# Batch reduction of the key-value products: pair combination moved from TensorE to VectorE ahead of the token sum, with the closing order of output additions rearranged

A Trainium2 kernel in raw Bass, reviewed for correctness before it was run.

## The reference

~~~python
import numpy as np
import jax
import jax.numpy as jnp
def _softmax(x, axis=-1):
    return jax.nn.softmax(x, axis=axis)
def _gelu(x):
    return jax.nn.gelu(x, approximate=True)
def _silu(x):
    return jax.nn.silu(x)
def _sigmoid(x):
    return jax.nn.sigmoid(x)
def _layernorm(x, axis=-1, eps=1e-05):
    m = jnp.mean(x, axis=axis, keepdims=True)
    v = jnp.var(x, axis=axis, keepdims=True)
    return (x - m) / jnp.sqrt(v + eps)
def _scatter_add(tgt, idx, src, axis=0):
    return tgt.at[idx].add(src)
def _segment_sum(src, seg, n):
    return jax.ops.segment_sum(src, seg, n)
kernel_name = 'mk_prb_d1_jaxref_r8_0ba156'
def setup_inputs(seed: int=0):
    np.random.seed(seed)
    _w = jnp.asarray
    def _L0_attn_setup():
        import jax, jax.numpy as jnp
        import numpy as np
        B, S, D = (4, 512, 256)
        IDENTITY_WEIGHT = 0.5
        ROT_DIM = D // 2
        def _layernorm(x, gamma, beta, eps=1e-05):
            mu = jnp.mean(x, axis=-1, keepdims=True)
            var = jnp.var(x, axis=-1, keepdims=True)
            return (x - mu) * jax.lax.rsqrt(var + eps) * gamma + beta
        def _rotary(t, rot_dim, theta=10000.0):
            seq = t.shape[-2]
            inv_freq = 1.0 / theta ** (jnp.arange(0, rot_dim, 2, dtype=jnp.float32) / rot_dim)
            freqs = jnp.arange(seq, dtype=jnp.float32)[:, None] * inv_freq[None, :]
            freqs = jnp.repeat(freqs, 2, axis=-1)
            cos, sin = (jnp.cos(freqs), jnp.sin(freqs))
            t_rot, t_pass = (t[..., :rot_dim], t[..., rot_dim:])
            x1, x2 = (t_rot[..., 0::2], t_rot[..., 1::2])
            rot_half = jnp.stack([-x2, x1], axis=-1).reshape(t_rot.shape)
            return jnp.concatenate([t_rot * cos + rot_half * sin, t_pass], axis=-1)
        def _cos_sim(x):
            return x / jnp.linalg.norm(x, axis=-1, keepdims=True)
        key = jax.random.key(seed)
        ks = jax.random.split(key, 3)
        scale = 0.02
        return {'X': jax.random.normal(ks[0], (B, S, D), jnp.float32), 'W_in': jax.random.normal(ks[1], (D, 3 * D), jnp.float32) * scale, 'b_in': jnp.zeros((3 * D,), jnp.float32), 'W_out': jax.random.normal(ks[2], (D, D), jnp.float32) * scale, 'b_out': jnp.zeros((D,), jnp.float32), 'gamma': jnp.ones((D,), jnp.float32), 'beta': jnp.zeros((D,), jnp.float32)}
    _L0_attn_in = _L0_attn_setup()
    def _L0_ffn_setup():
        import jax, jax.numpy as jnp
        import numpy as np
        B, S, H = (1, 256, 256)
        E, K, I = (16, 4, 176)
        IS = 352
        CAP = 128
        key = jax.random.key(seed)
        ks = jax.random.split(key, 8)
        sc = 0.02
        return {'hidden_states': jax.random.normal(ks[0], (B, S, H), jnp.float32), 'gate_w': jax.random.normal(ks[1], (E, H), jnp.float32) * sc, 'w_gate': jax.random.normal(ks[2], (E, H, I), jnp.float32) * sc, 'w_up': jax.random.normal(ks[3], (E, H, I), jnp.float32) * sc, 'w_down': jax.random.normal(ks[4], (E, I, H), jnp.float32) * sc, 'sw_gate': jax.random.normal(ks[5], (H, IS), jnp.float32) * sc, 'sw_up': jax.random.normal(ks[6], (H, IS), jnp.float32) * sc, 'sw_down': jax.random.normal(ks[7], (IS, H), jnp.float32) * sc}
    _L0_ffn_in = _L0_ffn_setup()
    _d = {'L0_attn_X': _L0_attn_in['X'], 'L0_attn_W_in': _L0_attn_in['W_in'], 'L0_attn_b_in': _L0_attn_in['b_in'], 'L0_attn_W_out': _L0_attn_in['W_out'], 'L0_attn_b_out': _L0_attn_in['b_out'], 'L0_attn_gamma': _L0_attn_in['gamma'], 'L0_attn_beta': _L0_attn_in['beta'], 'L0_ffn_gate_w': _L0_ffn_in['gate_w'], 'L0_ffn_w_gate': _L0_ffn_in['w_gate'], 'L0_ffn_w_up': _L0_ffn_in['w_up'], 'L0_ffn_w_down': _L0_ffn_in['w_down'], 'L0_ffn_sw_gate': _L0_ffn_in['sw_gate'], 'L0_ffn_sw_up': _L0_ffn_in['sw_up'], 'L0_ffn_sw_down': _L0_ffn_in['sw_down']}
    _x0 = _d['L0_attn_X']
    _d['L0_attn_X'] = jax.random.normal(jax.random.fold_in(jax.random.key(seed), 1), (2, 1024, 256), dtype=_x0.dtype)
    del _x0
    return _d
def reference(L0_attn_X, L0_attn_W_in, L0_attn_b_in, L0_attn_W_out, L0_attn_b_out, L0_attn_gamma, L0_attn_beta, L0_ffn_gate_w, L0_ffn_w_gate, L0_ffn_w_up, L0_ffn_w_down, L0_ffn_sw_gate, L0_ffn_sw_up, L0_ffn_sw_down):
    def _L0_attn_ref(X, W_in, b_in, W_out, b_out, gamma, beta):
        import jax, jax.numpy as jnp
        import numpy as np
        B, S, D = (4, 512, 256)
        IDENTITY_WEIGHT = 0.5
        ROT_DIM = D // 2
        def _layernorm(x, gamma, beta, eps=1e-05):
            mu = jnp.mean(x, axis=-1, keepdims=True)
            var = jnp.var(x, axis=-1, keepdims=True)
            return (x - mu) * jax.lax.rsqrt(var + eps) * gamma + beta
        def _rotary(t, rot_dim, theta=10000.0):
            seq = t.shape[-2]
            inv_freq = 1.0 / theta ** (jnp.arange(0, rot_dim, 2, dtype=jnp.float32) / rot_dim)
            freqs = jnp.arange(seq, dtype=jnp.float32)[:, None] * inv_freq[None, :]
            freqs = jnp.repeat(freqs, 2, axis=-1)
            cos, sin = (jnp.cos(freqs), jnp.sin(freqs))
            t_rot, t_pass = (t[..., :rot_dim], t[..., rot_dim:])
            x1, x2 = (t_rot[..., 0::2], t_rot[..., 1::2])
            rot_half = jnp.stack([-x2, x1], axis=-1).reshape(t_rot.shape)
            return jnp.concatenate([t_rot * cos + rot_half * sin, t_pass], axis=-1)
        def _cos_sim(x):
            return x / jnp.linalg.norm(x, axis=-1, keepdims=True)
        Xn = _layernorm(X, gamma, beta)
        QKV = Xn @ W_in + b_in
        Q, K, V = jnp.split(QKV, 3, axis=-1)
        K = _rotary(K, ROT_DIM)
        V = _rotary(V, ROT_DIM)
        A = jnp.sum(_cos_sim(K) * _cos_sim(V), axis=-2)
        A = (1.0 - IDENTITY_WEIGHT) * A + IDENTITY_WEIGHT
        Y = A[:, None, :] * Q
        Y = Y @ W_out + b_out
        return Y + X
    def _L0_ffn_ref(hidden_states, gate_w, w_gate, w_up, w_down, sw_gate, sw_up, sw_down):
        import jax, jax.numpy as jnp
        import numpy as np
        B, S, H = (1, 256, 256)
        E, K, I = (16, 4, 176)
        IS = 352
        CAP = 128
        b, s, h = hidden_states.shape
        x = hidden_states.reshape(-1, h)
        T = x.shape[0]
        scores = jax.nn.softmax(x @ gate_w.T, axis=-1)
        topk_w, topk_i = jax.lax.top_k(scores, K)
        topk_w = topk_w / (topk_w.sum(-1, keepdims=True) + 1e-20)
        flat_i = topk_i.reshape(-1)
        flat_w = topk_w.reshape(-1)
        order = jnp.argsort(flat_i)
        se = flat_i[order]
        counts = jax.ops.segment_sum(jnp.ones_like(flat_i), flat_i, num_segments=E)
        starts = jnp.cumsum(counts) - counts
        rank = jnp.arange(T * K) - starts[se]
        tok = order // K
        slot = jnp.where(rank < CAP, rank, CAP)
        buf = jnp.full((E, CAP + 1), T, dtype=jnp.int32).at[se, slot].set(tok)[:, :CAP]
        wbuf = jnp.zeros((E, CAP + 1), x.dtype).at[se, slot].set(flat_w[order])[:, :CAP]
        xpad = jnp.concatenate([x, jnp.zeros((1, h), x.dtype)], axis=0)
        xg = xpad[buf]
        gact = jax.nn.silu(jnp.einsum('ech,ehi->eci', xg, w_gate))
        mid = gact * jnp.einsum('ech,ehi->eci', xg, w_up)
        eout = jnp.einsum('eci,eih->ech', mid, w_down) * wbuf[..., None]
        y = jnp.zeros((T + 1, h), x.dtype).at[buf.reshape(-1)].add(eout.reshape(-1, h))[:T]
        shared = jax.nn.silu(x @ sw_gate) * (x @ sw_up) @ sw_down
        return (y + shared).reshape(b, s, h)
    x = L0_attn_X
    xn = _layernorm(x, axis=-1)
    x = x + _L0_attn_ref(xn, L0_attn_W_in, L0_attn_b_in, L0_attn_W_out, L0_attn_b_out, L0_attn_gamma, L0_attn_beta) + _L0_ffn_ref(xn, L0_ffn_gate_w, L0_ffn_w_gate, L0_ffn_w_up, L0_ffn_w_down, L0_ffn_sw_gate, L0_ffn_sw_up, L0_ffn_sw_down)
    return x
_drawn_inputs = setup_inputs
def setup_inputs(seed=0):
    import zlib
    import numpy as np
    out = dict(_drawn_inputs(seed))
    spreads = {'L0_attn_b_in': (0.0, 0.623),
     'L0_attn_b_out': (0.0, 0.518),
     'L0_attn_gamma': (1.0, 0.6),
     'L0_attn_beta': (0.0, 2.0)}
    factors = {'L0_ffn_gate_w': 8.0,
     'L0_ffn_w_gate': 8.0,
     'L0_ffn_w_up': 8.0,
     'L0_ffn_w_down': 8.0,
     'L0_ffn_sw_gate': 5.763,
     'L0_ffn_sw_up': 5.702,
     'L0_ffn_sw_down': 5.69}
    for name, (base, spread) in spreads.items():
        noise = np.random.default_rng([zlib.crc32(name.encode()), seed]).standard_normal(out[name].shape)
        drawn = base * np.exp(spread * noise) if base else spread * noise
        out[name] = jnp.asarray(drawn.astype(out[name].dtype))
    for name, factor in factors.items():
        out[name] = (out[name] * factor).astype(out[name].dtype)
    return out
~~~

## The kernel before

This version passed the check below.

Parts that the change does not touch are left out, as marked.

~~~python
from contextlib import ExitStack
import concourse.bass as bass
from concourse import mybir
P = 128
TOKENS, D, BATCH = 2048, 256, 2
TILES = TOKENS // P
G = 4
GROUPS = TILES // G
TILES_B = TILES // BATCH
DC = D // P
ROT = D // 2
HALF = ROT // 2
E, TOP, CAP = 16, 4, 128
I = 176
I2 = I - P
UP2 = 64
IP = 96
GU = 2 * P + UP2 + I2
VR = D + E
VRK = VR + D
IS = 352
SC = [P, P, IS - 2 * P]
ROW = D + E
SLOT_A, SLOT_B = 8, 16
EPS = 1e-5
WARM_UP = 5
XW = D + 2
INV, RSTD = 0, D + 1
RANK_OFF = 64 - 15 / 32
ROUND = 12582912.0
XG = 6
LOADS = ((0, 2), (2, 4), (4, 8), (8, 12), (12, 16))
ROOTS = ((0, 2), (2, 4), (4, 6), (6, 8), (8, 12), (12, 16))
KEY_STEPS = ((), (), (), (), (), (), (), (0,), (1,), (2,), (3,), (4,), (5,), (6,), (), (7,))
KEYS_IN = 8
CHOSEN, NO_LOGIT = -3e38, 3e38
FILL = (("S", 0, 2), ("D", 0, 0), ("D", 0, 1), ("S", 1, 0), ("S", 1, 1), ("S", 1, 2), ("D", 1, 0), ("D", 1, 1),
        ("S", 2, 0), ("S", 2, 1), None, ("S", 2, 2), ("D", 2, 0), ("D", 2, 1), ("S", 3, 0), ("S", 3, 1),
        ("S", 3, 2), ("D", 3, 0), ("D", 3, 1))
KEYS = ((), (0,), (1, 2), (3, 4), (5,), (6,), (7,), (8, 9), (10, 11), (12,), (13,), (14,), (15,), (), (), ())
SUMS = {9: 0, 14: 1}
M_BANK = (7, 4)
SQUARES = ("", "V4 V5 V6 V7", "K4 K5 K6 K7", "V8 V9 V10", "V11 K8 K9", "K10 K11", "V12 V13 V14", "V15 K12 K13", "K14 K15") + ("",) * 7
WEIGHTS = {1: 0, 3: 1, 6: 2, 9: 3}
MIX_BANK = (2, 3, 5, 1, 2, 3, 5, 1, 4, 0, 2, 3, 5, 1, 4, 0)
F32 = mybir.dt.float32
F32R = mybir.dt.float32r
F16 = mybir.dt.float16
BF16 = mybir.dt.bfloat16
I32 = mybir.dt.int32
U32 = mybir.dt.uint32
ALU = mybir.AluOpType
ACT = mybir.ActivationFunctionType
AX = mybir.AxisListType
C_ID = 0
C_C0 = C_ID + P
C_C2 = C_C0 + P
C_EXP = C_C2 + P
C_ASEL = C_EXP + E
C_TOK = C_ASEL + SLOT_A
C_SPARE = C_TOK + TILES
C_ALL = C_SPARE + 1
H_TRI = 0
H_ONE = H_TRI + P
H_EXP = H_ONE + P
H_IB = H_EXP + E
H_IA = H_IB + SLOT_B * E
H_OFF = H_IA + SLOT_A * E
H_ALL = H_OFF + 1
def layer(nc, x, w_in, bias, b_out, wq_t, w_out, gb, gam_row, bet_row, w_gu, w_dn, sw_gu, sw_last, sw_d, trig, consts, halfs, out):
    ctx = ExitStack()
    with ctx:
        def sb(name, shape, dt=F32):
            return ctx.enter_context(nc.sbuf_tensor(name, shape, dt))
        def sem(name):
            return ctx.enter_context(nc.semaphore(name))
        def sems(name, n):
            return [sem(f"{name}{i}") for i in range(n)]
        rows = nc.dram_tensor("rows", (TOKENS + CAP, ROW), F32, kind="Internal").ap()
        ysum = nc.dram_tensor("ysum", (TOKENS + CAP, D), F32, kind="Internal").ap()
# ... lines 81 to 98 left out
        x_all = sb("x_all", [P, TILES, D])
        k_all = yin = x_all
        xn_all = sb("xn_all", [P, TILES, XW])
        sh = xn_all[:, :, 1:D + 1]
        xt_all = sb("xt_all", [P, TILES, 2, DC, P], F32R)
        vr_all = sb("vr_all", [P, TILES, VR])
        st6, mv, rr, vv, nm = sb("st6", [P, G, 6]), sb("mv", [P, TILES, 2]), sb("rr", [P, TILES]), sb("vv", [P, TILES]), sb("nm", [P, TILES])
        pw, s2 = sb("pw", [P, TILES, 2]), sb("s2", [P, TILES])
        nrm, wprod, wtok = sb("nrm", [P, TILES, 2]), sb("wprod", [P, TILES]), sb("wtok", [P, TILES])
        junk = sb("junk", [P, 4, D], BF16)
        acc = sb("acc", [P, BATCH, 2 * D])
        zero = acc[:, :, :].rearrange("p b n -> p (b n)")[:, 0:ROW]
        cs, acol = sb("cs", [P, BATCH, 4]), sb("acol", [P, BATCH, DC])
        mx, left = sb("mx", [P, TILES, TOP + 8]), sb("left", [P, TILES, E])
        mask16 = sb("mask16", [P, TILES, E], F16)
        ex, em, wd = sb("ex", [P, TILES, E]), sb("em", [P, 2 * G, E]), sb("wd", [P, TILES, E])
        zsum, esum, einv = sb("zsum", [P, TILES]), sb("esum", [P, TILES]), sb("einv", [P, TILES])
        ra, rb = sb("ra", [P, G, E], F16), sb("rb", [P, G, E], F16)
        diag, tb = sb("diag", [P, SLOT_B, E]), sb("tb", [P, SLOT_B])
        spread = sb("spread", [P, SLOT_A, SLOT_B], F16)
        one_junk = sb("one_junk", [P, 1])
        slot_e, idx = sb("slot_e", [P, E]), sb("idx", [P, E], I32)
        xg, eo = sb("xg", [P, XG, ROW]), sb("eo", [P, G, D])
        xgt, sil, mid = sb("xgt", [P, 2, DC, P]), sb("sil", [P, 2, 2, P]), sb("mid", [P, 2, 2, P])
        smid_s = sb("smid_s", [P, 3, 2, G * P], F32R)
# ... lines 124 to 144 left out
        bank = [ctx.enter_context(nc.psum_tensor(f"bank{i}", [P, 512], F32)) for i in range(8)]
# ... lines 146 to 163 left out
        mx_done, left_done, mask_done, exs_done, exp_done = (
            sem(n) for n in ("mx_done", "left_done", "mask_done", "exs_done", "exp_done"))
        rank_done, ra_done, rb_done, hot_done, oat_done, oat_pool, table_done = (
            sem(n) for n in ("rank_done", "ra_done", "rb_done", "hot_done", "oat_done", "oat_pool", "table_done"))
        wd_chain, wd_done, tb_chain, spread_done, slot_done, idx_done = (
            sem(n) for n in ("wd_chain", "wd_done", "tb_chain", "spread_done", "slot_done", "idx_done"))
        xt_e, xgt_done, gu_done, silu_done, mid_done, d_done, eo_done, scat_done = (
            sem(n) for n in ("xt_e", "xgt_done", "gu_done", "silu_done", "mid_done", "d_done", "eo_done", "scat_done"))
        sh_done, sg_done, sm_done, hi_m, lo_m, dn_done, kept = (
            sem(n) for n in ("sh_done", "sg_done", "sm_done", "hi_m", "lo_m", "dn_done", "kept"))
        vsq_done, ksq_done, wp_done, w_done, prod_done, tab_done, acc_done = (
            sem(n) for n in ("vsq_done", "ksq_done", "wp_done", "w_done", "prod_done", "tab_done", "acc_done"))
        red_done, cs_done, comb_done, acol_done, aw_done, m_done, m_hi, m_lo = (
            sem(n) for n in ("red_done", "cs_done", "comb_done", "acol_done", "aw_done", "m_done", "m_hi", "m_lo"))
        s2_done, att_done, half_done, ot_pool, ot_dve = (
            sem(n) for n in ("s2_done", "att_done", "half_done", "ot_pool", "ot_dve"))
        y_in, out_sent = sems("y_in", GROUPS), sems("out_sent", 2 * GROUPS)
        x_v = x.rearrange("b (t p) d -> p (b t) d", p=P)
        x_rows = x.rearrange("b s d -> (b s) d")
        out_v = out.rearrange("b (t p) d -> p (b t) d", p=P)
        rows_v = rows.rearrange("(t p) d -> p t d", p=P)
        ysum_v = ysum.rearrange("(t p) d -> p t d", p=P)
        w_v = w_in.rearrange("(c p) n -> p c n", p=P)
        def unit_bank(n):
            return (6, 2)[n % 2] if n <= E else n - 11
        def load_of(t):
# ... lines 190 to 198 left out
        def _(sp):
# ... lines 200 to 217 left out
            load_x(3)
            sp.dma_start(cst[:, P:C_ALL], consts[:, P:C_ALL]).then_inc(cst_in, 16)
            sp.dma_start(hst[:, :], halfs).then_inc(cst_in, 16)
            load_x(4)
# ... lines 222 to 252 left out
            for e in range(G, E):
                sp.wait_ge(gu_done, e - G + 1)
                sp.wait_ge(d_done, e - G + 1)
                load_expert(e)
            sp.wait_ge(acc_done, TILES)
            sp.wait_ge(scat_done, 16 * E)
            for g in (2, 3, 0, 1):
                sp.dma_start(yin[:, g * G:(g + 1) * G, :], ysum_v[:, g * G:(g + 1) * G, :]).then_inc(y_in[g], 16)
            for t in range(0, 2 * G, 2):
                if t < G:
                    sp.wait_ge(ot_dve, 2)
                else:
                    sp.wait_ge(ot_pool, t + 2)
# ... lines 266 to 269 left out
        def _(pool):
# ... lines 271 to 275 left out
            pool.memset(one_row[:, :], 1.0).then_inc(ones_set, 1)
            pool.memset(one_col[:, :], 1.0).then_inc(ones_set, 1)
            pool.memset(mx[:, :, 0:TOP], NO_LOGIT).then_inc(ones_set, 1)
            pool.memset(expo[:, :, 0], 0.5).then_inc(ones_set, 1)
# ... lines 280 to 284 left out
            pool.memset(wdn[:, :, 1, :], 0.0).then_inc(tails_set, 1)
            pool.memset(acc[:, :, :].rearrange("p b n -> p (b n)")[:, ROW:], 0.0).then_inc(zero_set, 1)
            def spread_of(k):
                a, b = ROOTS[k]
                pool.wait_ge(rr_done, k + 1)
                nc.gpsimd.tensor_tensor(vv[:, a:b], mv[:, a:b, 1], rr[:, a:b], ALU.mult).then_inc(v2_pool, 1)
                nc.gpsimd.tensor_scalar(nm[:, a:b], mv[:, a:b, 0], -1.0, 0.0, ALU.mult, ALU.add).then_inc(v2_pool, 1)
                pool.wait_ge(v2_pool, 3 * k - 1)
                nc.gpsimd.tensor_scalar(pw[:, a:b, 0], vv[:, a:b], 1.0, EPS, ALU.mult, ALU.add).then_inc(v2_pool, 1)
                pool.wait_ge(v2_pool, 3 * k)
                nc.gpsimd.tensor_tensor(xn_all[:, a:b, INV:RSTD + 1:RSTD - INV], pw[:, a:b, :], expo[:, 0:b - a, :], ALU.pow).then_inc(pow_done, 1)
# ... lines 296 to 394 left out
        def _(act):
            act.dma_start(gb_cols[:, :], gb).then_inc(gb_in, 16)
            act.dma_start(bin_row, bias).then_inc(bias_in, 16)
            act.dma_start(cst[:, 0:P], consts[:, 0:P]).then_inc(id_in, 16)
            act.wait_ge(ones_set, 8)
            nc.scalar.activation(one_junk[:, :], one_col[:, :], ACT.Exp).then_inc(table_set, 1)
            def weights_hi(k, cs_, n, after):
                act.wait_ge(wf_done, after)
# ... lines 403 to 416 left out
            def tokens_of(g):
# ... lines 418 to 420 left out
                for j in range(G if g < 2 else 2):
                    t = G * g + j
                    nc.scalar.activation(oat[:, g % 2, j, :], oa[:, g % 2, j, :], ACT.Copy, scale=cst[:, C_TOK + t:C_TOK + t + 1]).then_inc(oat_done, 1)
            def exps(a, b):
                act.wait_ge(exs_done, b // G)
# ... lines 426 to 469 left out
            act.wait_ge(table_set, 1)
            nc.scalar.activation(one_junk[:, :], one_col[:, :], ACT.Silu).then_inc(table_set, 1)
            def shared(q, pair):
                g, c = q // 3, q % 3
# ... lines 474 to 496 left out
                nc.scalar.activation(sil[0:I2, k, 1, :], bank[k][0:I2, 2 * P:3 * P], ACT.Silu).then_inc(silu_done, 1)
            def weigh(e):
                j = e % G
                if e >= G:
                    act.wait_ge(scat_done, 16 * (e - G + 1))
                if e == 2:
                    act.wait_ge(bq_done, 1)
                if e == 3:
                    act.wait_ge(wq_done, 1)
                act.wait_ge(d_done, e + 1)
                nc.scalar.activation(eo[:, j, :], bank[5][:, 0:D], ACT.Copy, scale=xg[:, e % XG, D + e:D + e + 1]).then_inc(eo_done, 1)
            def scaled_out(b):
                act.wait_ge(acol_done, 2 * b + 2)
                act.wait_ge(mix_in, 32)
                for c in range(DC):
                    nc.scalar.activation(aw[:, b, c, :], wo[:, c, :], ACT.Copy, scale=acol[:, b, c:c + 1]).then_inc(aw_done, 1)
            def mix_hi(b):
                act.wait_ge(k_done, TILES)
                act.wait_ge(mb_done, b + 1)
                nc.scalar.activation(m_s[:, b, :, 0, :], bank[M_BANK[b]][:, :].rearrange("p (c n) -> p c n", c=DC), ACT.Copy).then_inc(m_hi, 1)
            evac(0)
            shared(0, 0)
            act.wait_ge(sw_in, 64)
            nc.scalar.activation(swd_s[:, 0:2, 0, :], swd[:, :, :], ACT.Copy).then_inc(swd_hi, 1)
            nc.scalar.activation(swd_s[0:SC[2], 2, 0, :], swd_2[0:SC[2], :], ACT.Copy).then_inc(swd_hi, 1)
# ... lines 522 to 556 left out
        def _(dve):
            def stats(a, b):
# ... lines 559 to 567 left out
                if b == ROOTS[k][1]:
                    a = ROOTS[k][0]
                    dve.wait_ge(ag_done, b)
                    nc.vector.tensor_scalar(pw[:, a:b, 1], mv[:, a:b, 1], EPS, None, ALU.add).then_inc(ve_done, 1)
                    dve.wait_ge(ve_done, k + 1)
                    nc.vector.reciprocal(rr[:, a:b], pw[:, a:b, 1]).then_inc(rr_done, 1)
            def first_tiles():
                a, b = ROOTS[0]
                dve.wait_ge(rr_done, 1)
                nc.vector.tensor_tensor(vv[:, a:b], mv[:, a:b, 1], rr[:, a:b], ALU.mult).then_inc(vv_done, 1)
                dve.wait_ge(vv_done, 1)
                nc.vector.tensor_scalar(pw[:, a:b, 0], vv[:, a:b], EPS, None, ALU.add).then_inc(v2_done, 1)
                dve.wait_ge(pow_done, 1)
                for t in range(a, b):
                    nc.vector.tensor_scalar(sh[:, t, :], x_all[:, t, :], mv[:, t, 0:1], xn_all[:, t, RSTD:RSTD + 1],
                                            ALU.subtract, ALU.mult).then_inc(first_done, 1)
            def lo_one(t):
                dve.wait_ge(hi_done, t + 1)
                nc.vector.tensor_tensor(xt_all[:, t, 1, :, :], bank[t][:, 0:D].rearrange("p (c n) -> p c n", c=DC),
                                        f(xt_all[:, t, 0, :, :]), ALU.subtract).then_inc(lo_done, 1)
            def lo_pair(u):
                dve.wait_ge(hi_done, u + 2)
                pair = slice(2 * u, 2 * u + 2)
                nc.vector.tensor_tensor(xt_all[:, pair, 1, :, :].rearrange("p t c n -> p t (c n)"),
                                        bank[(u + 1) % 2][:, :].rearrange("p (t n) -> p t n", t=2),
                                        f(xt_all[:, pair, 0, :, :]).rearrange("p t c n -> p t (c n)"), ALU.subtract).then_inc(lo_done, 1)
            def largest(t):
                dve.wait_ge(v_kept, t + 1)
# ... lines 596 to 602 left out
            def below_top(g):
                grp = slice(G * g, G * g + G)
                nc.vector.tensor_tensor(ex[:, grp, :], vr_all[:, grp, D:VR], mx[:, grp, TOP:TOP + 1].to_broadcast([P, G, E]), ALU.subtract).then_inc(exs_done, 1)
            def choose(g):
                grp = slice(G * g, G * g + G)
# ... lines 608 to 611 left out
            def one_hots(g):
# ... lines 613 to 615 left out
                if g:
                    dve.wait_ge(hot_done, 2 * g)
                nc.vector.tensor_scalar(ra[:, :, :], cols, ROUND, -ROUND, ALU.add, ALU.add).then_inc(ra_done, 1)
                dve.wait_ge(ra_done, g + 1)
                nc.vector.tensor_tensor(rb[:, :, :], cols, ra[:, :, :], ALU.subtract).then_inc(rb_done, 1)
                if g == 0:
                    dve.wait_ge(klo_done, 1)
# ... lines 623 to 656 left out
            def down_rest():
                dve.wait_ge(swd_hi, 2)
                nc.vector.tensor_tensor(swd_s[:, 0:2, 1, :], swd[:, :, :], f(swd_s[:, 0:2, 0, :]), ALU.subtract).then_inc(swd_lo, 1)
                nc.vector.tensor_tensor(swd_s[0:SC[2], 2, 1, :], swd_2[0:SC[2], :], f(swd_s[0:SC[2], 2, 0, :]), ALU.subtract).then_inc(swd_lo, 1)
            def query_bias():
                dve.wait_ge(gr_in, 48)
                pq = ph[:, 3, :].rearrange("p (c n) -> p c n", c=DC)
                nc.vector.tensor_tensor(pq, wqt[:, :, :], bet_b.unsqueeze(1).to_broadcast([P, DC, D]), ALU.mult).then_inc(bq_done, 1)
                dve.wait_ge(bq_done, 1)
                nc.vector.tensor_reduce(bqs[:, :], pq, axis=AX.X, op=ALU.add).then_inc(bq_done, 1)
                dve.wait_ge(bq_done, 2)
                nc.vector.tensor_tensor(bqc[:, :], bqs[:, :], bq, ALU.add).then_inc(bqc_done, 1)
            stats(0, 2)
            first_tiles()
# ... lines 671 to 673 left out
            dve.wait_ge(sv_done, 2)
            nc.vector.tensor_tensor(wf[:, :, D:VR], wi[:, :, D:VR], bank[7][:, 0:E].unsqueeze(1).to_broadcast([P, DC, E]), ALU.subtract).then_inc(wf_done, 1)
            fold(1, slice(0, D), bank[5])
            dve.wait_ge(sv_done, 3)
            fold(0, slice(0, D), bank[6])
            for k, c in enumerate((1, 0)):
                dve.wait_ge(whi_done, k + 1)
                nc.vector.tensor_tensor(wkvr_s[:, c, 1, 0:VR], wf[:, c, 0:VR], f(wkvr_s[:, c, 0, 0:VR]), ALU.subtract).then_inc(wlo_done, 1)
                lo_one(k)
            stats(4, 6)
            stats(6, 8)
            for t in range(TILES):
# ... lines 686 to 698 left out
                if t == 5:
                    stats(14, 16)
                    dve.wait_ge(whi_done, 3)
                    nc.vector.tensor_tensor(wkvr_s[:, :, 1, VR:VRK], wf[:, :, VR:VRK], f(wkvr_s[:, :, 0, VR:VRK]), ALU.subtract).then_inc(klo_done, 1)
                if t == 9:
                    shared_fold(0)
# ... lines 705 to 713 left out
            weights(3 * G, TILES)
            dve.wait_ge(table_done, GROUPS)
            nc.vector.tensor_tensor(diag[:, :, :], bank[6][:, 0:E * SLOT_B].rearrange("p (b e) -> p b e", e=E),
                                    cst[:, C_EXP:C_EXP + E].unsqueeze(1).to_broadcast([P, SLOT_B, E]), ALU.mult).then_inc(tb_chain, 1)
            dve.wait_ge(tb_chain, 1)
            nc.vector.tensor_reduce(tb[:, :], diag[:, :, :], axis=AX.X, op=ALU.add).then_inc(tb_chain, 1)
            dve.wait_ge(tb_chain, 2)
            nc.vector.tensor_tensor(spread[:, :, :], tb[:, :].unsqueeze(1).to_broadcast([P, SLOT_A, SLOT_B]),
                                    cst[:, C_ASEL:C_ASEL + SLOT_A].unsqueeze(2).to_broadcast([P, SLOT_A, SLOT_B]), ALU.mult).then_inc(spread_done, 1)
            dve.wait_ge(slot_done, 1)
            nc.vector.tensor_scalar(slot_e[:, :], bank[6][:, 256:256 + E], 0.0, cst[:, C_SPARE:C_SPARE + 1], ALU.is_equal, ALU.mult).then_inc(tb_chain, 1)
            dve.wait_ge(tb_chain, 3)
            nc.vector.scalar_tensor_tensor(idx[:, :], bank[6][:, 256:256 + E], -1.0, slot_e[:, :], ALU.add, ALU.add).then_inc(idx_done, 1)
            for c in (1, 2):
                shared_fold(c)
# ... lines 729 to 731 left out
            def shared_mid(q, pair):
# ... lines 733 to 735 left out
                dve.wait_ge(sg_done, q + 1)
                nc.vector.tensor_tensor(smid[0:n, k, :], sg[0:n, k, :], bank[pair + 1][0:n, :], ALU.mult).then_inc(sm_done, 1)
            def shared_lo(q):
                n, k = SC[q % 3], q % 2
                dve.wait_ge(hi_m, q + 1)
                nc.vector.tensor_tensor(smid_s[0:n, q % 3, 1, :], smid[0:n, k, :], f(smid_s[0:n, q % 3, 0, :]), ALU.subtract).then_inc(lo_m, 1)
            def keep(n):
                g, q = FILL[n][1], FILL[n][2]
                dve.wait_ge(xn_saved, 16 * GROUPS)
                dve.wait_ge(dn_done, 2 * g + q + 1)
                pair = slice(g * G + 2 * q, g * G + 2 * q + 2)
                nc.vector.tensor_tensor(sh[:, pair, :], sh[:, pair, :], bank[unit_bank(n)][:, :].rearrange("p (j n) -> p j n", j=2), ALU.add).then_inc(kept, 1)
            def gated(e):
                k = e % 2
# ... lines 750 to 753 left out
                dve.wait_ge(silu_done, 2 * e + 2)
                nc.vector.tensor_tensor(mid[:, k, 0, :], sil[:, k, 0, :], bank[k][:, P:2 * P], ALU.mult).then_inc(mid_done, 1)
                nc.vector.tensor_tensor(mid[0:I2, k, 1, :], sil[0:I2, k, 1, :], bank[k][UP2:UP2 + I2, 2 * P:3 * P], ALU.mult).then_inc(mid_done, 1)
            def products(i):
                j = i % 4
                k_, v_ = k_all[:, i, :], vr_all[:, i, 0:D]
                if i >= 4:
                    dve.wait_ge(acc_done, i - 3)
                v2 = v_[:, 0:ROT].rearrange("p (a n) -> p a n", a=2)[:, ::-1, :]
                nc.vector.tensor_tensor(ph[:, j, D + ROT:2 * D].rearrange("p (a n) -> p a n", a=2),
                                        k_[:, 0:ROT].rearrange("p (a n) -> p a n", a=2), v2, ALU.mult).then_inc(prod_done, 1)
                nc.vector.tensor_tensor(ph[:, j, 0:D], k_, v_, ALU.mult).then_inc(prod_done, 1)
            def rotate(i):
                j = i % 4
                dve.wait_ge(trg_in, 16)
                dve.wait_ge(prod_done, 2 * i + 2)
                pxy = ph[:, j, :].rearrange("p (a n) -> p a n", n=ROT)[:, 0:4:3, :]
                nc.vector.tensor_tensor(ph[:, j, D:2 * D].rearrange("p (a n) -> p a n", a=2), pxy,
                                        trg[:, i % TILES_B, :].rearrange("p (a n) -> p a n", a=2), ALU.mult).then_inc(tab_done, 1)
            def accumulate(i):
                b = i // TILES_B
                if i:
                    dve.wait_ge(acc_done, i)
                dve.wait_ge(tab_done, i + 1)
                dve.wait_ge(w_done, i // G + 1)
                nc.vector.scalar_tensor_tensor(acc[:, b, :], ph[:, i % 4, :], wtok[:, i:i + 1], acc[:, b, :], ALU.mult, ALU.add).then_inc(acc_done, 1)
            def sums(b):
                dve.wait_ge(red_done, b + 1)
                nc.vector.tensor_copy(cs[:, b, :], bank[4][:, 0:4]).then_inc(cs_done, 1)
            def columns(b):
                dve.wait_ge(comb_done, b + 1)
                nc.vector.tensor_scalar(acol[:, b, 0:1], bank[5][:, 4:5], 0.5, None, ALU.add).then_inc(acol_done, 1)
                nc.vector.tensor_scalar(acol[:, b, 1:2], cs[:, b, 1:2], 0.5, 0.5, ALU.mult, ALU.add).then_inc(acol_done, 1)
            def add_bout(b):
                dve.wait_ge(mix_in, 32)
                dve.wait_ge(m_done, b * DC + 2)
                row = bank[M_BANK[b]][0:1, 0:D]
                nc.vector.tensor_tensor(row, row, bout_row[:, :], ALU.add).then_inc(mb_done, 1)
            def mix_lo(b):
                dve.wait_ge(m_hi, b + 1)
                nc.vector.tensor_tensor(m_s[:, b, :, 1, :], bank[M_BANK[b]][:, :].rearrange("p (c n) -> p c n", c=DC), f(m_s[:, b, :, 0, :]),
                                        ALU.subtract).then_inc(m_lo, 1)
            shared_mid(0, 0)
            down_rest()
            shared_lo(0)
            dve.wait_ge(table_done, GROUPS)
            dve.wait_ge(pads_saved, 32)
            dve.wait_ge(zero_set, 2)
            for e in range(E):
                last = FILL[e - 1] if e else ("S", 0, 1)
                q = 3 * last[1] + last[2] if last and last[0] == "S" else None
                if last and q is None:
                    keep(e - 1)
                if e - 1 in SUMS:
                    columns(SUMS[e - 1])
                if q is not None:
                    shared_mid(q, unit_bank(e - 1) if e else 2)
                if q is not None:
                    shared_lo(q)
                gated(e)
                if e == 12:
                    add_bout(0)
                    mix_lo(0)
                if e in SUMS:
                    sums(SUMS[e])
                for i in KEYS[e]:
                    products(i)
                for i in KEYS[e - 1] if e else ():
                    accumulate(i)
                for i in KEYS[e]:
                    rotate(i)
            shared_mid(10, unit_bank(E - 1))
            shared_lo(10)
            shared_mid(11, unit_bank(E))
            add_bout(1)
            nc.vector.reciprocal(s2[:, :], xn_all[:, :, INV]).then_inc(s2_done, 1)
            dve.wait_ge(s2_done, 1)
            def mix(t):
                dve.wait_ge(kept, 2 * (t // G) + 2)
                if t in range(2 * G, 3 * G):
                    dve.wait_ge(ot_pool, t - 2 * G + 1)
                dve.wait_ge(att_done, t + 1)
                nc.vector.scalar_tensor_tensor(sh[:, t, :], bank[MIX_BANK[t]][:, 0:D], s2[:, t:t + 1], sh[:, t, :], ALU.mult, ALU.add).then_inc(half_done, 1)
            def add_y(g):
                grp = slice(g * G, g * G + G)
                dve.wait_ge(y_in[g], 16)
                nc.vector.tensor_tensor(sh[:, grp, :], sh[:, grp, :], yin[:, grp, :], ALU.add).then_inc(ot_dve, 1)
            shared_lo(11)
            mix(0)
            mix_lo(1)
            for t in range(1, 2 * G):
                mix(t)
            add_y(3)
            dve.wait_ge(ot_dve, 1)
            keep(17)
            keep(18)
            mix(2 * G)
            mix(2 * G + 1)
            dve.wait_ge(half_done, G)
            add_y(0)
            for t in range(2 * G + 2, TILES):
                mix(t)
        @block.tensor
        def _(pe):
            pe.wait_ge(warm_set, 1)
            for _ in range(WARM_UP):
                nc.tensor.matmul(bank[0][:, 0:2 * P], warm[:, 0:P], warm, start=True, stop=True)
            def last_row(dst, cols):
                return nc.tensor.matmul(dst, last_gam[:, :], wi[:, 0, cols], start=True, stop=True)
            def last_row_and_bias(k, dst, cols):
                for c in range(DC):
                    nc.tensor.matmul(dst, shift[:, c, :], wi[:, c, cols], start=c == 0, stop=False)
                if k == 0:
                    pe.wait_ge(bias_in, 16)
                nc.tensor.matmul(dst, minus_row[:, :], bin_row[:, k * D:(k + 1) * D], start=False, stop=True).then_inc(sv_done, 1)
            def turn_one(t):
                pe.wait_ge(first_done, t + 1)
# ... lines 871 to 932 left out
            last_row(bank[5][:, 0:D], slice(0, D)).then_inc(sv_done, 1)
            nc.tensor.matmul(bank[7][:, 0:E], one_row[:, :], wi[0:1, 0, D:VR], start=True, stop=True).then_inc(sv_done, 1)
            last_row_and_bias(0, bank[6][:, 0:D], slice(0, D))
            pe.wait_ge(id_in, 16)
# ... lines 937 to 975 left out
            def unit(n):
                if n >= 2 and n <= E and FILL[n - 2]:
# ... lines 978 to 980 left out
                    else:
                        pe.wait_ge(kept, 2 * g + c + 1)
                if FILL[n][0] == "D":
                    shared_down(n)
# ... lines 985 to 1008 left out
                        last = nc.tensor.matmul(bank[k][0:n, q * P:(q + 1) * P], wgu[:, j, c, lo_:lo_ + n], xgt[:, k, c, :], start=c == 0, stop=c == DC - 1)
                last.then_inc(gu_done, 1)
            def down(e):
                j, k = e % G, e % 2
                pe.wait_ge(mid_done, 2 * e + 2)
                if e == 0:
                    pe.wait_ge(k_kept, TILES)
                else:
                    pe.wait_ge(eo_done, e)
                nc.tensor.matmul(bank[5][:, 0:D], mid[:, k, 0, :], wdn[:, j, 0, :], start=True, stop=False)
                nc.tensor.matmul(bank[5][:, 0:D], mid[0:IP, k, 1, :], wdn[0:IP, j, 1, :], start=False, stop=True).then_inc(d_done, 1)
            def reduce_tokens(b, e):
                pe.wait_ge(acc_done, TILES_B * (b + 1))
                pe.wait_ge(xgt_done, e + 2)
                for q in range(4):
                    last = nc.tensor.matmul(bank[4][:, q:q + 1], acc[:, b, q * P:(q + 1) * P], one_col[:, :], start=True, stop=True)
                last.then_inc(red_done, 1)
            def combine(b, e):
                pe.wait_ge(cs_done, b + 1)
                pe.wait_ge(eo_done, e)
                nc.tensor.matmul(bank[5][:, 4:5], cst[:, C_C0:C_C0 + P], cs[:, b, 0:1], start=True, stop=False)
                nc.tensor.matmul(bank[5][:, 4:5], cst[:, C_C2:C_C2 + P], cs[:, b, 2:3], start=False, stop=False)
                nc.tensor.matmul(bank[5][:, 4:5], cst[:, C_C2:C_C2 + P], cs[:, b, 3:4], start=False, stop=True).then_inc(comb_done, 1)
            def mixing(b, c):
                pe.wait_ge(aw_done, DC * (b + 1))
                pe.wait_ge(wq_done, 3)
                dst = bank[M_BANK[b]][:, c * D:(c + 1) * D]
                for k in range(DC):
                    last = nc.tensor.matmul(dst, wqt[:, k, c * P:(c + 1) * P], aw[:, b, k, :], start=k == 0, stop=k == DC - 1)
                last.then_inc(m_done, 1)
            def mixed(t):
                b, dst = t // TILES_B, bank[MIX_BANK[t]][:, 0:D]
                pe.wait_ge(m_lo, b + 1)
                earlier = [u for u in range(t) if MIX_BANK[u] == MIX_BANK[t]]
                if earlier:
# ... lines 1044 to 1056 left out
            pe.wait_ge(spread_done, 1)
            nc.tensor.matmul(bank[6][:, 256:256 + E], spread[:, :, :].rearrange("p a b -> p (a b)"), exp16, start=True, stop=True).then_inc(slot_done, 1)
            keys(KEYS_IN + 6)
            keys(KEYS_IN + 7)
            pe.wait_ge(sw_lo, 1)
            pe.wait_ge(lo_done, los_of(TILES - 1))
            shared(0, 0)
            turn_rows(0)
            pe.wait_ge(v_kept, TILES)
            pe.wait_ge(sw_lo, 2)
            shared(1, 2)
            pe.wait_ge(sw_lo, 3)
            for e in range(E):
                if e == 0:
                    pe.wait_ge(sm_done, 1)
                    gate_up(0)
                if e + 1 < E:
                    turn_rows(e + 1)
                if e:
                    gate_up(e)
                if e in SUMS:
                    reduce_tokens(SUMS[e], e)
                if e - 1 in SUMS:
                    pe.wait_ge(acol_done, 2 * SUMS[e - 1] + 2)
                if e:
                    down(e - 1)
                if e == 14:
                    pe.wait_ge(m_lo, 1)
                if e == 0:
                    pe.wait_ge(idx_done, 1)
                if e == 1:
                    pe.wait_ge(sm_done, 2)
                if FILL[e]:
                    unit(e)
                if e in SUMS:
                    combine(SUMS[e], e)
                if e == 11:
                    mixing(0, 0)
                    mixing(0, 1)
            unit(16)
            pe.wait_ge(xgt_done, E)
            mixing(1, 0)
            mixing(1, 1)
            pe.wait_ge(sm_done, 11)
            for t in range(2 * G):
                if t == 2:
                    pe.wait_ge(eo_done, E)
                if t == 3:
                    pe.wait_ge(mid_done, 2 * E)
# ... lines 1106 to 1111 left out
def kernel(L0_attn_X, L0_attn_W_in, L0_attn_b_in, L0_attn_W_out, L0_attn_b_out, L0_attn_gamma, L0_attn_beta,
# ... lines 1113 to 1117 left out
    turned = np.roll(np.arange(D), 1)
    w_in, b_in = np.asarray(L0_attn_W_in), np.asarray(L0_attn_b_in)
    q_cols, k_cols, v_cols = (order + k * D for k in range(3))
    w_vrk = np.concatenate([w_in[:, v_cols], np.asarray(L0_ffn_gate_w).T, w_in[:, k_cols]], axis=1)
    w_gate, w_up = np.asarray(L0_ffn_w_gate), np.asarray(L0_ffn_w_up)
    gap = np.zeros((E, D, UP2 - I2), np.float32)
    w_gu = np.concatenate([w_gate[:, :, :P], w_up[:, :, :P], w_gate[:, :, P:], gap, w_up[:, :, P:]], axis=2)
    sw = np.concatenate([np.asarray(L0_ffn_sw_gate), np.asarray(L0_ffn_sw_up)], axis=1)
    gamma, beta = np.asarray(L0_attn_gamma)[turned], np.asarray(L0_attn_beta)[turned]
    seq = TOKENS // BATCH
    inv = (1.0 / np.float32(10000.0) ** (np.arange(0, ROT, 2, dtype=np.float32) / np.float32(ROT))).astype(np.float32)
    angle = (np.arange(seq, dtype=np.float32)[:, None] * inv[None, :]).astype(np.float64)
    cos, sin = np.cos(2 * angle) / 4, np.sin(2 * angle) / 4
    trig = np.concatenate([cos, -cos, -sin, -sin], axis=1).astype(np.float32)
    p = np.arange(P)
    same = (p[:, None] % HALF) == (p[None, :] % HALF)
    consts = np.zeros((P, C_ALL), np.float32)
    consts[:, C_ID:C_ID + P] = np.eye(P)
    consts[:, C_C0:C_C0 + P] = 0.25 * same
    consts[:, C_C2:C_C2 + P] = np.where(p[None, :] < HALF, 1.0, -1.0) * same
    consts[:, C_EXP:C_EXP + E] = (p[:, None] % E) == np.arange(E)[None, :]
    consts[:, C_ASEL:C_ASEL + SLOT_A] = (p[:, None] // E) == np.arange(SLOT_A)[None, :]
    consts[:, C_TOK:C_TOK + TILES] = P * np.arange(TILES)[None, :] + p[:, None] + 1
    consts[:, C_SPARE] = TOKENS + 1 + p
    halfs = np.zeros((P, H_ALL), np.float16)
    halfs[:, H_TRI:H_TRI + P] = (p[:, None] < p[None, :]) / 16 - 64 * np.eye(P)
    halfs[:, H_ONE:H_ONE + P] = 1 / 16
    halfs[:, H_EXP:H_EXP + E] = (p[:, None] % E) == np.arange(E)[None, :]
    halfs[:, H_IB:H_IB + SLOT_B * E] = np.repeat(np.arange(SLOT_B) / 16 - 15 / 32, E)[None, :]
    halfs[:, H_IA:H_IA + SLOT_A * E] = np.repeat(np.arange(SLOT_A), E)[None, :]
    halfs[:, H_OFF] = 16 * RANK_OFF
    ins = {
# ... lines 1150 to 1158 left out
    for name, a in ins.items():
        a = np.ascontiguousarray(a)
        arrays[f"in_{name}"] = a
        args.append(nc.dram_tensor(f"in_{name}", a.shape, mybir.dt.from_np(a.dtype), kind="ExternalInput").ap())
    args.append(nc.dram_tensor("out", (BATCH, TOKENS // BATCH, D), F32, kind="ExternalOutput").ap())
# ... lines 1164 to 1167 left out
~~~

## The change

The rotary pair combination used to follow the sum over tokens, as three small matmuls with constant matrices between two trips through PSUM. It now runs on VectorE, on the per-partition accumulators, before the token sum. Two one-column matmuls and a single affine then give both halves of the attention column, so the two constant matrices, a PSUM round trip and two semaphores go away. In the tail, the routed-expert addition for the last token group moves behind the last two shared-expert additions, so that VectorE need not wait for that DMA so early.

~~~diff
--- before.py
+++ after.py
@@ -52,11 +52,9 @@
 ALU = mybir.AluOpType
 ACT = mybir.ActivationFunctionType
 AX = mybir.AxisListType
 C_ID = 0
-C_C0 = C_ID + P
-C_C2 = C_C0 + P
-C_EXP = C_C2 + P
+C_EXP = C_ID + P
 C_ASEL = C_EXP + E
 C_TOK = C_ASEL + SLOT_A
 C_SPARE = C_TOK + TILES
 C_ALL = C_SPARE + 1
@@ -107,9 +105,9 @@
         nrm, wprod, wtok = sb("nrm", [P, TILES, 2]), sb("wprod", [P, TILES]), sb("wtok", [P, TILES])
         junk = sb("junk", [P, 4, D], BF16)
         acc = sb("acc", [P, BATCH, 2 * D])
         zero = acc[:, :, :].rearrange("p b n -> p (b n)")[:, 0:ROW]
-        cs, acol = sb("cs", [P, BATCH, 4]), sb("acol", [P, BATCH, DC])
+        pre, acol = sb("pre", [P, BATCH, P]), sb("acol", [P, BATCH, DC])
         mx, left = sb("mx", [P, TILES, TOP + 8]), sb("left", [P, TILES, E])
         mask16 = sb("mask16", [P, TILES, E], F16)
         ex, em, wd = sb("ex", [P, TILES, E]), sb("em", [P, 2 * G, E]), sb("wd", [P, TILES, E])
         zsum, esum, einv = sb("zsum", [P, TILES]), sb("esum", [P, TILES]), sb("einv", [P, TILES])
@@ -172,10 +170,10 @@
         sh_done, sg_done, sm_done, hi_m, lo_m, dn_done, kept = (
             sem(n) for n in ("sh_done", "sg_done", "sm_done", "hi_m", "lo_m", "dn_done", "kept"))
         vsq_done, ksq_done, wp_done, w_done, prod_done, tab_done, acc_done = (
             sem(n) for n in ("vsq_done", "ksq_done", "wp_done", "w_done", "prod_done", "tab_done", "acc_done"))
-        red_done, cs_done, comb_done, acol_done, aw_done, m_done, m_hi, m_lo = (
-            sem(n) for n in ("red_done", "cs_done", "comb_done", "acol_done", "aw_done", "m_done", "m_hi", "m_lo"))
+        pre_done, red_done, acol_done, aw_done, m_done, m_hi, m_lo = (
+            sem(n) for n in ("pre_done", "red_done", "acol_done", "aw_done", "m_done", "m_hi", "m_lo"))
         s2_done, att_done, half_done, ot_pool, ot_dve = (
             sem(n) for n in ("s2_done", "att_done", "half_done", "ot_pool", "ot_dve"))
         y_in, out_sent = sems("y_in", GROUPS), sems("out_sent", 2 * GROUPS)
         x_v = x.rearrange("b (t p) d -> p (b t) d", p=P)
@@ -505,9 +503,9 @@
                     act.wait_ge(wq_done, 1)
                 act.wait_ge(d_done, e + 1)
                 nc.scalar.activation(eo[:, j, :], bank[5][:, 0:D], ACT.Copy, scale=xg[:, e % XG, D + e:D + e + 1]).then_inc(eo_done, 1)
             def scaled_out(b):
-                act.wait_ge(acol_done, 2 * b + 2)
+                act.wait_ge(acol_done, b + 1)
                 act.wait_ge(mix_in, 32)
                 for c in range(DC):
                     nc.scalar.activation(aw[:, b, c, :], wo[:, c, :], ACT.Copy, scale=acol[:, b, c:c + 1]).then_inc(aw_done, 1)
             def mix_hi(b):
@@ -776,15 +774,20 @@
                     dve.wait_ge(acc_done, i)
                 dve.wait_ge(tab_done, i + 1)
                 dve.wait_ge(w_done, i // G + 1)
                 nc.vector.scalar_tensor_tensor(acc[:, b, :], ph[:, i % 4, :], wtok[:, i:i + 1], acc[:, b, :], ALU.mult, ALU.add).then_inc(acc_done, 1)
-            def sums(b):
+            def together(b):
+                half = acc[:, b, :].rearrange("p (q a n) -> p q a n", q=4, a=2)
+                dve.wait_ge(acc_done, TILES_B * (b + 1))
+                nc.vector.tensor_tensor(acc[:, b, 2 * P:3 * P], acc[:, b, 2 * P:3 * P], acc[:, b, 3 * P:4 * P], ALU.add).then_inc(pre_done, 1)
+                dve.wait_ge(pre_done, 4 * b + 1)
+                nc.vector.tensor_tensor(half[:, 0:4:2, 0, :], half[:, 0:4:2, 0, :], half[:, 0:4:2, 1, :], ALU.add).then_inc(pre_done, 1)
+                dve.wait_ge(pre_done, 4 * b + 2)
+                nc.vector.scalar_tensor_tensor(pre[:, b, 0:HALF], half[:, 0, 0, :], 0.5, half[:, 2, 0, :], ALU.mult, ALU.add).then_inc(pre_done, 1)
+                nc.vector.scalar_tensor_tensor(pre[:, b, HALF:P], half[:, 0, 0, :], 0.5, half[:, 2, 0, :], ALU.mult, ALU.subtract).then_inc(pre_done, 1)
+            def columns(b):
                 dve.wait_ge(red_done, b + 1)
-                nc.vector.tensor_copy(cs[:, b, :], bank[4][:, 0:4]).then_inc(cs_done, 1)
-            def columns(b):
-                dve.wait_ge(comb_done, b + 1)
-                nc.vector.tensor_scalar(acol[:, b, 0:1], bank[5][:, 4:5], 0.5, None, ALU.add).then_inc(acol_done, 1)
-                nc.vector.tensor_scalar(acol[:, b, 1:2], cs[:, b, 1:2], 0.5, 0.5, ALU.mult, ALU.add).then_inc(acol_done, 1)
+                nc.vector.tensor_scalar(acol[:, b, :], bank[4][:, 0:DC], 0.5, 0.5, ALU.mult, ALU.add).then_inc(acol_done, 1)
             def add_bout(b):
                 dve.wait_ge(mix_in, 32)
                 dve.wait_ge(m_done, b * DC + 2)
                 row = bank[M_BANK[b]][0:1, 0:D]
@@ -803,10 +806,8 @@
                 last = FILL[e - 1] if e else ("S", 0, 1)
                 q = 3 * last[1] + last[2] if last and last[0] == "S" else None
                 if last and q is None:
                     keep(e - 1)
-                if e - 1 in SUMS:
-                    columns(SUMS[e - 1])
                 if q is not None:
                     shared_mid(q, unit_bank(e - 1) if e else 2)
                 if q is not None:
                     shared_lo(q)
@@ -814,15 +815,17 @@
                 if e == 12:
                     add_bout(0)
                     mix_lo(0)
                 if e in SUMS:
-                    sums(SUMS[e])
+                    columns(SUMS[e])
                 for i in KEYS[e]:
                     products(i)
                 for i in KEYS[e - 1] if e else ():
                     accumulate(i)
                 for i in KEYS[e]:
                     rotate(i)
+                if e + 1 in SUMS:
+                    together(SUMS[e + 1])
             shared_mid(10, unit_bank(E - 1))
             shared_lo(10)
             shared_mid(11, unit_bank(E))
             add_bout(1)
@@ -842,16 +845,17 @@
             mix(0)
             mix_lo(1)
             for t in range(1, 2 * G):
                 mix(t)
-            add_y(3)
-            dve.wait_ge(ot_dve, 1)
             keep(17)
             keep(18)
             mix(2 * G)
+            dve.wait_ge(kept, 2 * GROUPS)
+            add_y(3)
             mix(2 * G + 1)
             dve.wait_ge(half_done, G)
             add_y(0)
+            dve.wait_ge(ot_dve, 1)
             for t in range(2 * G + 2, TILES):
                 mix(t)
         @block.tensor
         def _(pe):
@@ -1017,19 +1021,12 @@
                     pe.wait_ge(eo_done, e)
                 nc.tensor.matmul(bank[5][:, 0:D], mid[:, k, 0, :], wdn[:, j, 0, :], start=True, stop=False)
                 nc.tensor.matmul(bank[5][:, 0:D], mid[0:IP, k, 1, :], wdn[0:IP, j, 1, :], start=False, stop=True).then_inc(d_done, 1)
             def reduce_tokens(b, e):
-                pe.wait_ge(acc_done, TILES_B * (b + 1))
+                pe.wait_ge(pre_done, 4 * b + 4)
                 pe.wait_ge(xgt_done, e + 2)
-                for q in range(4):
-                    last = nc.tensor.matmul(bank[4][:, q:q + 1], acc[:, b, q * P:(q + 1) * P], one_col[:, :], start=True, stop=True)
-                last.then_inc(red_done, 1)
-            def combine(b, e):
-                pe.wait_ge(cs_done, b + 1)
-                pe.wait_ge(eo_done, e)
-                nc.tensor.matmul(bank[5][:, 4:5], cst[:, C_C0:C_C0 + P], cs[:, b, 0:1], start=True, stop=False)
-                nc.tensor.matmul(bank[5][:, 4:5], cst[:, C_C2:C_C2 + P], cs[:, b, 2:3], start=False, stop=False)
-                nc.tensor.matmul(bank[5][:, 4:5], cst[:, C_C2:C_C2 + P], cs[:, b, 3:4], start=False, stop=True).then_inc(comb_done, 1)
+                nc.tensor.matmul(bank[4][:, 0:1], pre[:, b, :], one_col[:, :], start=True, stop=True)
+                nc.tensor.matmul(bank[4][:, 1:2], acc[:, b, P:2 * P], one_col[:, :], start=True, stop=True).then_inc(red_done, 1)
             def mixing(b, c):
                 pe.wait_ge(aw_done, DC * (b + 1))
                 pe.wait_ge(wq_done, 3)
                 dst = bank[M_BANK[b]][:, c * D:(c + 1) * D]
@@ -1069,16 +1066,16 @@
             for e in range(E):
                 if e == 0:
                     pe.wait_ge(sm_done, 1)
                     gate_up(0)
+                if e - 1 in SUMS:
+                    pe.wait_ge(acol_done, SUMS[e - 1] + 1)
                 if e + 1 < E:
                     turn_rows(e + 1)
                 if e:
                     gate_up(e)
                 if e in SUMS:
                     reduce_tokens(SUMS[e], e)
-                if e - 1 in SUMS:
-                    pe.wait_ge(acol_done, 2 * SUMS[e - 1] + 2)
                 if e:
                     down(e - 1)
                 if e == 14:
                     pe.wait_ge(m_lo, 1)
@@ -1087,10 +1084,8 @@
                 if e == 1:
                     pe.wait_ge(sm_done, 2)
                 if FILL[e]:
                     unit(e)
-                if e in SUMS:
-                    combine(SUMS[e], e)
                 if e == 11:
                     mixing(0, 0)
                     mixing(0, 1)
             unit(16)
@@ -1126,16 +1121,13 @@
     gamma, beta = np.asarray(L0_attn_gamma)[turned], np.asarray(L0_attn_beta)[turned]
     seq = TOKENS // BATCH
     inv = (1.0 / np.float32(10000.0) ** (np.arange(0, ROT, 2, dtype=np.float32) / np.float32(ROT))).astype(np.float32)
     angle = (np.arange(seq, dtype=np.float32)[:, None] * inv[None, :]).astype(np.float64)
-    cos, sin = np.cos(2 * angle) / 4, np.sin(2 * angle) / 4
+    cos, sin = np.cos(2 * angle) / 2, np.sin(2 * angle) / 2
     trig = np.concatenate([cos, -cos, -sin, -sin], axis=1).astype(np.float32)
     p = np.arange(P)
-    same = (p[:, None] % HALF) == (p[None, :] % HALF)
     consts = np.zeros((P, C_ALL), np.float32)
     consts[:, C_ID:C_ID + P] = np.eye(P)
-    consts[:, C_C0:C_C0 + P] = 0.25 * same
-    consts[:, C_C2:C_C2 + P] = np.where(p[None, :] < HALF, 1.0, -1.0) * same
     consts[:, C_EXP:C_EXP + E] = (p[:, None] % E) == np.arange(E)[None, :]
     consts[:, C_ASEL:C_ASEL + SLOT_A] = (p[:, None] // E) == np.arange(SLOT_A)[None, :]
     consts[:, C_TOK:C_TOK + TILES] = P * np.arange(TILES)[None, :] + p[:, None] + 1
     consts[:, C_SPARE] = TOKENS + 1 + p
~~~

## The check

The check is the build for the chip, then a run in the instruction-level simulator with its race detector on. The run must end, and the outputs must be finite and agree with the reference within bounds. The ways it can end:

A. it passes
B. a data race: two accesses to the same memory (SBUF, PSUM or DRAM) that nothing orders, a PSUM bank conflict among them
C. a semaphore race: a wait that different increments can meet, or an increment or clear that is not ordered with a wait and can change what the wait sees
D. deadlock or hang: instructions wait on each other for ever, whether the build finds the cycle, the simulator stops, or the run times out
E. NaN or inf turns up in an output or on the way
F. wrong values: finite, but they differ from the reference by more than the check allows
G. a read of memory that was never written or still holds another tile's data, or an access out of bounds
H. the build refuses the kernel: no space, an operand or instruction that the hardware rules do not allow, or a check of the builder such as low-precision accumulation
I. the chip stops the program with an error

## The review, before the run

**Arithmetic.** The quarters of `acc` are kv of the rotated dims, kv of the passed dims, kv times (cos, -cos), and cross products times -sin.
- `together` adds quarter 3 to quarter 2, then folds the 64-wide halves of quarters 0 and 2. It forms `0.5*S + X` and `0.5*S - X`.
- With trig now divided by 2, these are the rotated products k1'v1' and k2'v2'. `columns` applies `0.5, 0.5`, which is the identity mix.
- Before, the factors were 0.25, trig/4 and +0.5, so the result is the same. Quarter 1 goes straight to the matmul and gets the same affine as before.
- Shapes agree: `half` is [P,4,2,64], `half[:, 0:4:2, 0, :]` is [P,2,64], and `pre[:, b, :]` as stationary operand against `one_col` gives [P,1].

**`pre_done`.** There are four increments per batch, all from VectorE.
- The inner waits are 1 and 2, then 5 and 6. PE waits for 4, then 8.
- Each read-after-write inside `together` has its own wait. The last two instructions write disjoint halves of `pre`.

**`acc`.** `together(0)` runs at the end of e=8, and accumulate(7) was issued at e=7. `together(1)` runs at the end of e=13, where accumulate(15) was issued.
- The `acc_done` waits of 8 and 16 can therefore be met.
- Accumulates 8 and 9 touch only batch 1.
- PE reads `acc[:, b, P:2 * P]`, which `together` does not write. Those sums are ordered through `acc_done`, then `pre_done`.

**Bank 4.** This place deserves the closest look, because the `cs_done` wait inside `combine` used to hold back the next `turn_rows`.
- `reduce_tokens` still waits for `xgt_done, e + 2` before it writes.
- `columns` reads after `red_done`, which sits on the second, in-order matmul.
- The next writer is `turn_rows(11)` at e=10. It now stands behind `pe.wait_ge(acol_done, SUMS[e - 1] + 1)`, which was moved above it.
- After e=14 there is no `turn_rows`. `mixing(1, ...)` waits for `aw_done`, which follows `acol_done`.
- The second `start=True` clears written-bits but not column 0's data, as the four-matmul form already relied on.

**Bank 5.** `combine` is gone, so from the expert loop on only `down`, `weigh` and the later mix use it. `down(e)` still waits for `eo_done, e`, so the dropped `acol_done` wait in front of `down` protects nothing now.

**Counts.** `acol_done` rises once per batch. ACT waits `b + 1` and PE waits 1, then 2. `red_done` rises once per batch.

**Deadlock.** `columns` stands where `sums` stood, after `gated(e)`, and waits for the same `red_done`.
- PE formerly waited for `cs_done` at the end of iteration e. It now waits for `acol_done` at the start of e+1, so the dependency is no stronger.
- `together` comes at the end of the preceding trip, before PE's wait needs it.

**Bank 7.** `mixing(0)` overwrites what `shared_mid(6)` reads at e=9. `columns(0)` still follows that read in VectorE order, and `down(10)` also waits for gated(10).

**Tail.** `keep(17)` and `keep(18)` bring `kept` to 8, since FILL has eight D units.
- `dve.wait_ge(kept, 2 * GROUPS)` orders them before `add_y(3)` on tiles 12–15.
- `mix(9)` and `add_y(0)` touch other tiles.
- `dve.wait_ge(ot_dve, 1)` stands before the loop that reaches mix(12). The first `ot_dve` increment is always `add_y(3)`, because VectorE completes in order.
- SP's wait for `ot_dve, 2` still means `add_y(0)` is done.
- The first writers of group 3 in the tail are now the keeps, which carry the `xn_saved` wait.

**Space and constants.** `cst` shrinks by 256 columns, or 1 KiB per partition, and `pre` takes 1 KiB. The remaining offsets derive from `C_EXP`, and host and device use the same names.

**Least trust.** The bank 4 handover from `columns` to `turn_rows(11)`, with the hidden bodies of `turn_rows` and `evac`. The visible waits close it.

Chances: A 93%, B 2%, C 1%, D 1%, E 0.5%, F 1%, G 0.5%, H 0.7%, I 0.3%.

Forecast: A

## The result

The version passed the check. It also gave the right result on a Trainium2 chip.

## An earlier try

An earlier version of this change failed with a data race:

~~~text
RaceCondition: Single-core race (core 0)
READ(xn_all) without proper synchronization with prior op WRITE(xn_all) which is DVE instruction #299, but this READ is only synchronized with DVE instructions through #294.
Prior Instruction I-1564 : DVE TensorTensor wait:S[dn_done]>=7 out=[dt.float32@xn_all_set+3097:[[4128, 128], [258, 2], [1, 256]]] in=[dt.float32@xn_all_set+3097:[[4128, 128], [258, 2], [1, 256]], dt.float32@bank6_set:[[512, 128], [1, 512]]] op=AluOpType.add  update:S[kept]++1
Current Instruction I-1573 : DVE TensorTensor wait:S[y_in3]>=16 out=[dt.float32@xn_all_set+3097:[[4128, 128], [258, 4], [1, 256]]] in=[dt.float32@xn_all_set+3097:[[4128, 128], [258, 4], [1, 256]], dt.float32@x_all_set+3072:[[4096, 128], [1, 1024]]] op=AluOpType.add  update:S[ot_dve]++1
~~~

From that version to this one:

~~~diff
--- before.py
+++ after.py
@@ -843,18 +843,19 @@
                 nc.vector.tensor_tensor(sh[:, grp, :], sh[:, grp, :], yin[:, grp, :], ALU.add).then_inc(ot_dve, 1)
             shared_lo(11)
             mix(0)
             mix_lo(1)
             for t in range(1, 2 * G):
                 mix(t)
             keep(17)
             keep(18)
             mix(2 * G)
+            dve.wait_ge(kept, 2 * GROUPS)
             add_y(3)
             mix(2 * G + 1)
             dve.wait_ge(half_done, G)
             add_y(0)
             dve.wait_ge(ot_dve, 1)
             for t in range(2 * G + 2, TILES):
                 mix(t)
         @block.tensor
         def _(pe):
~~~

## Which parts matter

Each of these was run through the same check:

- the change without its part at lines 846 to 851 (from `add_y(3)`) of the kernel before: passed the check

## Why

The change has two separate parts: the pair combination with its reduction, and the order of the tail. With the part from `add_y(3)` at lines 846 to 851 left out, the rest passed. So the new reduction does not need the new place of `add_y(3)`.

**Tail, group 3 of `sh`.** The earlier try decides this place. It issued `keep(17)`, `keep(18)`, `mix(2 * G)` and then `add_y(3)`, with no wait on the last keeps.
- The reported prior write waits for `dn_done` 7 and starts at element 3097, which is 12 × 258 + 1. That is `keep(17)` on tiles 12 and 13.
- The reported read waits for `y_in3` and covers four tiles from the same address. That is `add_y(3)`.
- The nearest wait on `kept` was inside `mix(8)`, where `2 * (t // G) + 2` is 6. FILL has eight "D" units, and `keep(17)` and `keep(18)` make increments 7 and 8, so a wait for 6 covers neither.
- Issue order on one engine did not count as ordering. `dve.wait_ge(kept, 2 * GROUPS)` waits for 8, and it is the only line that differs between the failing try and the passing version.

**Tail, `add_y(3)` before `mix(12)`.** In the kernel before, `dve.wait_ge(ot_dve, 1)` stood ahead of the keeps, and `mix(12)` followed the keeps through `kept` 8. Now the keeps come first. The wait on `ot_dve` stands before the loop that reaches tile 12, so `add_y(3)` is done before `mix(12)` reads the tile. Dropping it would leave a gap of the same kind as in the earlier try (not run).

**Bank 4.** `columns` reads `bank[4][:, 0:DC]` after `red_done`. The old `cs_done` wait in `combine` held PE at the end of the same trip. Now `pe.wait_ge(acol_done, SUMS[e - 1] + 1)` stands ahead of `turn_rows(e + 1)` in the next trip. Left in its old place, below `reduce_tokens`, it would not stand between that read and the next `turn_rows` (not run; the body of `turn_rows` is left out).

The two one-column matmuls share bank 4, both with `start=True`. By the Trainium skill's page "PSUM — Partial Sum Buffer", the second clears written-bits over the bank but no data, so column 0 keeps its sum.

**`acol_done`.** `columns` now raises it once per batch, so it ends at 2. ACT waits `b + 1`. Had the old `2 * b + 2` stayed, `scaled_out(0)` would wait for `columns(1)`, in DVE trip 14. DVE trip 12 comes earlier and waits in `add_bout(0)` for `mixing(0, ...)`. That needs `aw` from `scaled_out(0)`, which closes a deadlock (not run).

**`pre` and `acc`.** `together` gives four increments per batch. Its waits are `4 * b + 1` and `4 * b + 2`, and PE waits `4 * b + 4`. Each link on VectorE thus has its own wait. By the end of trip 8, accumulates 0 to 9 are issued. By the end of trip 13 all sixteen are, so the `acc_done` waits for 8 and 16 can be met.

**Numbers.** The old column was 0.25·S ± X + 0.5 with trig divided by 4. The new one is 0.5·(0.5·S ± X) + 0.5 with trig divided by 2, which is equal. Keeping the divisor at 4 would halve the rotary term (not run).

The evidence does not settle whether the moved `acol_done` wait or the moved `ot_dve` wait is needed, since no run drops either alone. It also says nothing about speed.

## On a chip

This version also gave the right result on a Trainium2 chip, so nothing is open for that run, though one right result does not show every timing. A same-engine read after a write can go wrong on silicon: the Trainium skill's page "VectorE: DVE Perf Modes" reports stale reads measured on trn2 between two consecutive VectorE instructions with no semaphore, and says that one VectorE instruction in between removed them. In the earlier try `mix(2 * G)` stood between `keep(18)` and `add_y(3)`. Whether the earlier try would have gone wrong on a chip is not shown.

## The review in hindsight

The forecast was right. In the tail, the step that decided it was "`dve.wait_ge(kept, 2 * GROUPS)` orders them before `add_y(3)` on tiles 12–15", backed by counting eight "D" units. That is exactly the line whose absence failed the earlier try. The step on `dve.wait_ge(ot_dve, 1)` closed the other half of the reordering.

One thing is missing. The review gave the least trust to the bank 4 handover, and the place that failed in the earlier try was the tail. It did not say that `mix(8)` waits only for `kept` 6, so that the single new wait carries the whole order between the keeps and `add_y(3)`.

## What to carry to other kernels

When in-place updates of one buffer are reordered on the same engine, list each pair that touches the same tiles, also with other instructions between, and find a wait that covers the earlier one's increment. The earlier try shows that issue order alone between two VectorE instructions that update the same tiles fails the race detector, and that a wait for 6 does not cover increments 7 and 8. When an operation moves from one side of another to the other, look for both orderings: the one that must be added and the one whose wait must move with it.
